# A change to a kernel

A Trainium2 kernel in raw Bass. Each change is traced through the code before it is run; then its result is given, and at the end why.

## The inputs

From the reference program:

~~~python
kernel_name = 'mk_early_fusion_d1_tok_img1024_r4_230333'
~~~

The reference program's inputs, by name, type and shape:

~~~text
x: float32 [64, 3, 96, 96]
txt: float32 [64, 32, 256]
L0_tok_W_lin: float32 [256, 768]
L0_tok_b_lin: float32 [256]
L0_tok_class_token: float32 [1, 1, 256]
L0_tok_position_embeddings: float32 [1, 37, 256]
L0_attn_W_dq: float32 [256, 64]
L0_attn_W_uq: float32 [64, 256]
L0_attn_q_ln_g: float32 [64]
L0_attn_q_ln_b: float32 [64]
L0_attn_W_dkv: float32 [256, 64]
L0_attn_W_ukv: float32 [64, 512]
L0_attn_kv_ln_g: float32 [64]
L0_attn_kv_ln_b: float32 [64]
L0_attn_W_o: float32 [256, 256]
L0_ffn_w12: float32 [8, 1024, 256]
L0_ffn_w3: float32 [8, 256, 512]
L0_ffn_gate_w: float32 [8, 256]
~~~

## The kernel

This version passes the check below. Parts that the changes do not touch are left out, as marked.

~~~python
import concourse.bass as bass
from concourse import mybir
from contextlib import ExitStack
P = 128
BATCH, IMG, TXT = 64, 36, 32
S = 1 + IMG + TXT
TOKENS = BATCH * S
TOKEN_TILES = -(-TOKENS // P)
PADDED = TOKEN_TILES * P
D = 256
F = 768
FK = F // P
DK = D // P
IMG_TOKENS = BATCH * IMG
PER_TILE = P // IMG
# ... lines 16 to 24 stand in the diff
HID = 512
HK = HID // P
TILES = (TOKENS * TOP - E) // P + E
OUT_ROWS = TOKENS + P
# ... lines 29 to 35 stand in the diff
    ACT = mybir.ActivationFunctionType
    AX = mybir.AxisListType
    h_rows = nc.dram_tensor("h_rows", [PADDED, D], fp32, kind="Internal").ap()
    normed_rows = nc.dram_tensor("normed_rows", [PADDED, D], fp32, kind="Internal").ap()
    ctx = ExitStack()
    with ctx:
        def sem(name):
            return ctx.enter_context(nc.semaphore(name))
        def sb(stack, name, shape, dt=fp32):
            return stack.enter_context(nc.sbuf_tensor(name, shape, dt))
        def ps(stack, name, shape, dt=fp32):
            return stack.enter_context(nc.psum_tensor(name, shape, dt))
        W3 = sb(ctx, "W3", [P, E * HK * D])
        W12 = [sb(ctx, "W12_0", [P, E * 2 * HID])]
        scores_all = sb(ctx, "scores_all", [P, TOKEN_TILES, E])
        ident = sb(ctx, "ident", [P, P])
        consts_ready = sem("consts_ready")
        pads_cleared = sem("pads_cleared")
        until_gate(nc, sb, ps, sem, locals())
        route_and_experts(nc, ctx, sb, ps, sem, locals())
def until_gate(nc, sb, ps, sem, env):
    with ExitStack() as ctx:
# ... lines 58 to 64 stand in the diff
        minus_half = sb(ctx, "minus_half", [P, 2])
        zero_rows = sb(ctx, "zero_rows", [P, D])
# ... lines 67 to 74 stand in the diff
        attention(nc, sb, ps, sem, env)
        output(nc, sb, ps, sem, env)
def after(eng, semaphore, value):
    if not (isinstance(value, int) and value <= 0):
        eng.wait_ge(semaphore, value)
def run_steps(eng, body, head, end, total, cycle=2):
    def peeled(n, count):
        body(n, n % cycle, lambda k: 0 <= n - k < count)
    for n in range(head):
        peeled(n, total)
    assert (end - head) % UNROLL == 0 and UNROLL % cycle == 0
    with eng.Fori(0, (end - head) // UNROLL) as i:
        for j in range(UNROLL):
            body(i * UNROLL + (head + j), (head + j) % cycle, lambda k: True)
    return peeled
def parity_count(unit, s, par):
    return 16 * unit * (s // 2 + 1) if isinstance(s, int) else (s - par + 2) * (8 * unit)
def row_of(rows, t):
    if isinstance(t, int):
# ... lines 94 to 104 stand in the diff
        w_lin_sb = sb(ctx, "w_lin_sb", [P, FK, D])
        patch_sb = [sb(ctx, f"patch_sb{n}", [P, FK * EMB]) for n in range(3)]
        emb_sb = [sb(ctx, f"emb_sb{n}", [EMB, D]) for n in range(2)]
        base_sb = sb(ctx, "base_sb", [EMB, D])
        img_pos_sb = sb(ctx, "img_pos_sb", [EMB, D])
        cls_sb = sb(ctx, "cls_sb", [BATCH, D])
        cls_pos_sb = sb(ctx, "cls_pos_sb", [BATCH, D])
        ps_emb = [ps(ctx, f"ps_emb{n}", [P, 512])[0:EMB, 0:D] for n in range(2)]
        patch_in = [sem(f"patch_in{n}") for n in range(3)]
        w_lin_in, small_in, base_in = sem("w_lin_in"), sem("small_in"), sem("base_in")
        emb_mm, emb_added = sem("emb_mm"), sem("emb_added")
# ... lines 116 to 122 stand in the diff
        @block.sync
        def _(sp):
            sp.dma_start(w_lin_sb[:, :, :], env["w_lin"].rearrange("(k p) d -> p k d", p=P)).then_inc(w_lin_in, 16)
            for t in range(IMG_TILES):
                n = batches(t) * IMG
                if t >= 3:
                    sp.wait_ge(emb_mm, t - 2)
                at = t * FK * EMB
                sp.dma_start(patch_sb[t % 3][:, 0:FK * n], patches[:, at:at + FK * n]).then_inc(patch_in[t % 3], 16)
                if t == 1:
                    sp.dma_start(w_down_sb[:, :, :],
# ... lines 134 to 146 stand in the diff
                                 env["gate"].rearrange("(k p) e -> p k e", p=P)).then_inc(small_in, 16)
# ... lines 148 to 177 stand in the diff
                act.wait_ge(emb_added, t + 1)
                for n in range(batches(t)):
                    act.dma_start(by_batch[t * PER_TILE + n, 1:1 + IMG, :],
                                  emb_sb[t % 2][n * IMG:(n + 1) * IMG, :]).then_inc(emb_stored[t % 2], 16)
            act.wait_ge(rows_laid, 32)
            for n in range(2):
                act.wait_ge(emb_stored[n], 16 * sum(batches(t) for t in range(n, IMG_TILES, 2)))
        @block.vector
        def _(dve):
            dve.wait_ge(base_in, 16 * (PER_TILE + 3))
            dve.tensor_tensor(base_sb[:, :], base_sb[:, :], img_pos_sb[:, :], ALU.add).then_inc(base_ready, 1)
            dve.tensor_tensor(cls_sb[:, :], cls_sb[:, :], cls_pos_sb[:, :], ALU.add).then_inc(base_ready, 1)
            dve.wait_ge(base_ready, 2)
            for t in range(IMG_TILES):
                n = batches(t) * IMG
                dve.wait_ge(emb_mm, t + 1)
                if t >= 2:
                    dve.wait_ge(emb_stored[t % 2], 16 * PER_TILE * (t // 2))
                dve.tensor_tensor(emb_sb[t % 2][0:n, :], ps_emb[t % 2][0:n, :], base_sb[0:n, :],
# ... lines 197 to 202 stand in the diff
                pe.wait_ge(patch_in[t % 3], 16 * (t // 3 + 1))
                if t >= 2:
                    pe.wait_ge(emb_added, t - 1)
                for k in range(FK):
                    mm = pe.matmul(ps_emb[t % 2][0:n, :], patch_sb[t % 3][:, k * n:(k + 1) * n], w_lin_sb[:, k, :],
                                   start=(k == 0), stop=(k == FK - 1))
                mm.then_inc(emb_mm, 1)
def compress(nc, sb, ps, sem, env):
    ALU, ACT = env["ALU"], env["ACT"]
    h_rows, rows, ident, minus_half, w_down_sb, gamma_sb, beta_sb, c_t = (
        env[n] for n in ("h_rows", "rows", "ident", "minus_half", "w_down_sb", "gamma_sb", "beta_sb", "c_t"))
    with ExitStack() as ctx:
# ... lines 215 to 233 left out
        N = TOKEN_TILES
        HEAD, ALL = 7, N + 4
        END = HEAD + (N - HEAD) // UNROLL * UNROLL
        block = ctx.enter_context(nc.Block())
        def run(eng, body):
            peeled = run_steps(eng, body, HEAD, END, N, cycle=4)
# ... lines 240 to 242 left out
        def _(sp):
            def body(s, quarter, active):
                par = quarter % 2
                if active(0):
                    if not isinstance(s, int) or s >= 2:
                        sp.wait_ge(loaded[par], parity_count(1, s - 2, par))
                    src = h_rows[s * P:(s + 1) * P, :] if isinstance(s, int) else h_rows[bass.ds(s * P, P), :]
                    sp.dma_start(row_of(rows, s), src).then_inc(loaded[par], 16)
# ... lines 251 to 253 left out
            def body(s, quarter, active):
                par = quarter % 2
                if active(0):
                    pool.wait_ge(mv1_done, s + 1)
                    after(pool, xn_ready, s - 1)
                    pool.tensor_tensor(rstd1[par][:, :], mv1[par][:, 1:2], minus_half[:, 0:1], ALU.pow).then_inc(rstd1_done, 1)
                if active(2):
                    pool.wait_ge(mv_c_done, s - 1)
                    after(pool, cn_ready, s - 3)
                    pool.tensor_tensor(rstd_c[par][:, :], mv_c[par][:, :, 1], minus_half[:, :], ALU.pow).then_inc(rstd_c_done, 1)
# ... lines 264 to 266 left out
            def body(s, quarter, active):
                par = quarter % 2
                if active(1):
                    act.wait_ge(xt_done, s)
                    after(act, down_done, s - 2)
                    act.activation(xn_t[1 - par][:, :, :], ps_xt[1 - par], ACT.Copy).then_inc(xt_copied, 1)
                if active(4):
                    act.wait_ge(ct_done, s - 3)
                    b = s - 4
                    dst = c_t[:, b * P:(b + 1) * P] if isinstance(b, int) else c_t[:, bass.ds(b * P, P)]
                    act.activation(dst, ps_ct[par], ACT.Identity, bias=beta_sb[:, 0:1],
                                   scale=gamma_sb[:, 0:1]).then_inc(ct_copied, 1)
            run(act, body)
        @block.tensor
        def _(pe):
            def body(s, quarter, active):
# ... lines 283 to 294 left out
                if active(1):
# ... lines 296 to 299 left out
                    mm.then_inc(xt_done, 1)
            run(pe, body)
        @block.vector
        def _(dve):
            def body(s, quarter, active):
# ... lines 305 to 309 left out
                if active(1):
                    dve.wait_ge(rstd1_done, s)
                    after(dve, xt_done, s - 2)
                    dve.tensor_scalar(xn[1 - par][:, :], row_of(rows, s - 1), mv1[1 - par][:, 0:1],
                                      rstd1[1 - par][:, 0:1], ALU.subtract, ALU.mult).then_inc(xn_ready, 1)
# ... lines 315 to 325 left out
                if active(0):
                    dve.tensor_scalar(mv1[par][:, 1:2], mv1[par][:, 1:2], EPS, None, ALU.add).then_inc(mv1_done, 1)
# ... lines 328 to 331 left out
                if active(3):
                    dve.wait_ge(rstd_c_done, s - 2)
                    after(dve, ct_done, s - 4)
                    for n in range(2):
                        last = dve.tensor_scalar(cn[1 - par][:, n * PROJ:(n + 1) * PROJ],
                                                 ps_down[(quarter - 3) % 4][:, n * PROJ:(n + 1) * PROJ], mv_c[1 - par][:, n, 0:1],
                                                 rstd_c[1 - par][:, n:n + 1], ALU.subtract, ALU.mult)
                    last.then_inc(cn_ready, 1)
                if active(2):
                    dve.wait_ge(aggr_c, s - 1)
                    dve.tensor_scalar(mv_c[par][:, :, 1], mv_c[par][:, :, 1], EPS, None, ALU.add).then_inc(mv_c_done, 1)
# ... lines 343 to 586 stand in the diff
    normed_rows = env["normed_rows"]
    out, rows, scores_all, ident, minus_half, w_o_sb, gate_sb, o_t = (
        env[n] for n in ("out", "rows", "scores_all", "ident", "minus_half", "w_o_sb", "gate_sb", "o_t"))
    with ExitStack() as ctx:
        o_tile = [sb(ctx, f"o_tile{n}", [P, DK, P]) for n in range(2)]
# ... lines 592 to 600 left out
        o_ready, wo_done, h_out_ready = sem("o_tile_ready"), sem("wo_done"), sem("h_out_ready")
# ... lines 602 to 608 left out
        N = TOKEN_TILES
        HEAD, ALL = 7, N + 4
        END = HEAD + (N - HEAD) // UNROLL * UNROLL
        block = ctx.enter_context(nc.Block())
        def run(eng, body):
            peeled = run_steps(eng, body, HEAD, END, N)
# ... lines 615 to 617 left out
        def _(sp):
            def body(s, par, active):
                if active(1):
                    sp.wait_ge(h_out_ready, s)
                    b = s - 1
                    dst = out[b * P:(b + 1) * P, :] if isinstance(b, int) else out[bass.ds(b * P, P), :]
                    sp.dma_start(dst, h_out[1 - par][:, :]).then_inc(h_stored[1 - par], 16)
                if active(2):
                    sp.wait_ge(xn2_ready, s - 1)
                    b = s - 2
                    dst = normed_rows[b * P:(b + 1) * P, :] if isinstance(b, int) else normed_rows[bass.ds(b * P, P), :]
                    sp.dma_start(dst, xn2[par][:, :]).then_inc(xn2_stored[par], 16)
# ... lines 630 to 635 left out
            def body(s, par, active):
                if active(1):
                    pool.wait_ge(mv2_done, s)
                    after(pool, xn2_ready, s - 2)
                    pool.tensor_tensor(rstd2[1 - par][:, :], mv2[1 - par][:, 1:2], minus_half[:, 0:1], ALU.pow).then_inc(rstd2_done, 1)
# ... lines 641 to 643 left out
            def body(s, par, active):
                if active(0):
                    after(act, wo_done, s - 1)
                    src = o_t[:, :, s * P:(s + 1) * P] if isinstance(s, int) else o_t[:, :, bass.ds(s * P, P)]
                    act.activation(o_tile[par][:, :, :], src, ACT.Copy).then_inc(o_ready, 1)
                if active(3):
                    act.wait_ge(x2t_done, s - 2)
                    after(act, gate_done, s - 4)
                    act.activation(xn2_t[1 - par][:, :, :], ps_x2t[1 - par], ACT.Copy).then_inc(x2t_copied, 1)
# ... lines 653 to 707 left out
def route_and_experts(nc, outer, sb, ps, sem, env):
    fp32, i32, ALU, ACT, AX = env["fp32"], env["i32"], env["ALU"], env["ACT"], env["AX"]
    out, normed_rows, scores_all, ident = (env[n] for n in ("out", "normed_rows", "scores_all", "ident"))
    NT = TOKEN_TILES
    ctx = ExitStack()
    with ctx:
        W12 = [*env["W12"], sb(ctx, "W12_1", [P, E * 2 * HID])]
        tie_rank = sb(ctx, "tie_rank", [P, E])
        before = sb(ctx, "before", [P, P])
# ... lines 717 to 719 left out
        first = [sb(ctx, f"first{n}", [P, NT, E]) for n in range(TOP)]
# ... lines 721 to 757 left out
        weight = [sb(ctx, f"weight{n}", [P, 1]) for n in range(2)]
# ... lines 759 to 767 left out
        W3 = env["W3"]
# ... lines 769 to 784 left out
        HEAD, END, ALL = 8, TILES - 4, TILES + 2
# ... lines 786 to 957 left out
            def body(s, par, active):
                if active(0):
                    act.wait_ge(xt_done, s + 1)
                    after(act, h_done, s - 1)
                    act.activation(x_t[par][:, :, :], ps_xt[:, :, :], ACT.Copy).then_inc(xt_copied, 1)
                if active(2):
                    act.wait_ge(ht_done, s - 1)
                    act.activation(hidden_t[0][:, :, :], ps_ht[:, :, :], ACT.Copy).then_inc(ht_copied, 1)
                if active(1):
                    act.wait_ge(h_done, s)
                    after(act, hidden_ready, s - 1)
                    act.activation(gated[:, :], ps_h[1 - par][:, 0, :], ACT.Silu).then_inc(silu_done, 1)
# ... lines 970 to 973 left out
        def _(pe):
# ... lines 975 to 990 left out
            def body(s, par, active):
# ... lines 992 to 995 left out
                if active(0):
                    pe.wait_ge(x_loaded[par], 16 * (s // 2 + 1) if isinstance(s, int) else (s - par + 2) * 8)
                    after(pe, xt_copied, s)
                    for k in range(DK):
                        mm = pe.transpose(ps_xt[:, k, :], x_in[par][:, k * P:(k + 1) * P], ident[:, :])
                    mm.then_inc(xt_done, 1)
                if active(2):
                    pe.wait_ge(hidden_ready, s - 1)
                    for c in range(HK):
                        mm = pe.transpose(ps_ht[:, c, :], hidden[par][:, c * P:(c + 1) * P], ident[:, :])
                    mm.then_inc(ht_done, 1)
                if active(1):
# ... lines 1008 to 1010 left out
                    for half in range(2):
                        for k in range(DK):
                            mm = pe.matmul(ps_h[1 - par][:, half, :], x_t[1 - par][:, k, :],
                                           W12[k][:, bass.ds(up_expert * (2 * HID) + half * HID, HID)],
                                           start=(k == 0), stop=(k == DK - 1))
                    mm.then_inc(h_done, 1)
                if active(2):
# ... lines 1018 to 1020 left out
                    for c in range(HK):
                        mm = pe.matmul(ps_y[:, 0:D], hidden_t[0][:, c, :],
                                       W3[:, bass.ds(down_expert * (HK * D) + c * D, D)],
                                       start=(c == 0), stop=(c == HK - 1))
                    mm.then_inc(y_done, 1)
            def expert_of(t):
                at = tile_expert_i[0:1, t:t + 1] if isinstance(t, int) else tile_expert_i[0:1, bass.ds(t, 1)]
                return pe.value_load(at, min_val=0, max_val=E - 1)
            peeled = run_steps(pe, body, HEAD, END, TILES)
            for s in range(END, ALL):
                peeled(s, TILES)
def kernel(**inputs):
# ... lines 1033 to 1036 left out
    a = {k: np.asarray(v) for k, v in inputs.items()}
    side = 16
    grid = 6
    x = a["x"].reshape(BATCH, 3, grid, side, grid, side)
# ... lines 1041 to 1046 stand in the diff
        "w_lin": a["L0_tok_W_lin"].T,
        "b_lin": a["L0_tok_b_lin"].reshape(1, D),
        "cls": a["L0_tok_class_token"].reshape(1, D),
        "pos": a["L0_tok_position_embeddings"].reshape(1 + IMG, D),
# ... lines 1051 to 1058 stand in the diff
        "gate": a["L0_ffn_gate_w"].T,
    }
    arrays = {k: np.ascontiguousarray(v) for k, v in arrays.items()}
# ... lines 1062 to 1064 left out
    build(nc, out=out, **args)
    r = run_bass_kernel_spmd(nc, [arrays], core_ids=[0])
    return r.results[0]["out"][0:TOKENS].reshape(BATCH, S, D)
~~~

## The check

Each version is built for the chip and then run in the instruction-level simulator with its race detector on. The run must end, and the outputs must be finite and agree with the reference within bounds. A version can fail by a data race, a semaphore race, a deadlock, NaN or inf, wrong values, a read of memory that it has not written, or a refusal by the build. The simulator fills memory that was never written with NaN and refuses most reads of bytes that still belong to an earlier tile. The race detector takes semaphore waits and drains, with what follows from them, as order. Queue order serves between TensorE's matmuls and transposes, except in the row-tile case below; on another engine it does not order a compute instruction's write after an earlier compute instruction's read, whatever the distance. It also counts as data races, when nothing orders them, two engines on one PSUM bank and 32-partition quadrant, reads included; two matmuls from different row tiles of one tiling mode into one bank and quadrant; and two Pool instructions in which different Q7 cores both read or both write the same 16 partitions, the cores being counted from each operand's start partition. A wait on an engine's compute instruction covers its earlier compute instructions. Most reads of SBUF or PSUM bytes last written under another tensor's name are refused, padding included.

## Change 1, to the kernel above

~~~diff
--- before.py
+++ after.py
@@ -16,9 +16,14 @@
 EMB = PER_TILE * IMG
 IMG_TILES = -(-BATCH // PER_TILE)
 HEADS, DH = 16, 16
-GROUPS = 4
-UNITS = HEADS // GROUPS
 PAIR = 2 * S
+PAIRS = HEADS // 2
+ROWS = 8
+SLOTS = -(-S // ROWS)
+KEYS = [3 * ROWS, 6 * ROWS, S]
+OFFSETS = [3 * sum(KEYS[:k]) for k in range(3)]
+WIDTH = 3 * sum(KEYS)
+REACH = S + SLOTS * ROWS
 PROJ = D // 4
 E = 8
 TOP = 2
@@ -29,7 +34,7 @@
 EPS = 1e-5
 UNROLL = 8
 MASKED = -1e30
-def build(nc, patches, txt, w_lin, b_lin, cls, pos, w_down, gamma, beta, w_uq, w_ukv, w_o, w12, w3, gate, out):
+def build(nc, patches, txt, w_lin, b_lin, cls, pos, w_down, gamma, beta, w_uq, w_uk, w_uv, w_o, w12, w3, gate, out):
     fp32 = mybir.dt.float32
     i32 = mybir.dt.int32
     ALU = mybir.AluOpType
@@ -58,7 +63,7 @@
         w_down_sb = sb(ctx, "w_down_sb", [P, DK, P])
         gamma_sb = sb(ctx, "gamma_sb", [P, 1])
         beta_sb = sb(ctx, "beta_sb", [P, 1])
-        w_qk = [sb(ctx, f"w_qk{n}", [P, UNITS, P]) for n in range(2)]
+        absorbed = sb(ctx, "absorbed", [P, PAIRS, P])
         w_v = sb(ctx, "w_v", [P, D])
         w_o_sb = sb(ctx, "w_o_sb", [P, DK, D])
         gate_sb = sb(ctx, "gate_sb", [P, DK, E])
@@ -67,8 +72,8 @@
         c_t = sb(ctx, "c_t", [P, PADDED])
         rows = sb(ctx, "rows", [P, TOKEN_TILES, D])
         o_t = sb(ctx, "o_t", [P, DK, PADDED])
-        k_diag = sb(ctx, "k_diag", [P, UNITS, GROUPS, PAIR])
-        v_sb = [sb(ctx, f"v_sb{n}", [S, HEADS, DH + 1]) for n in range(2)]
+        v_sb = [sb(ctx, f"v_sb{n}", [S, HEADS // 2, 4, DH]) for n in range(4)]
+        p_t = [sb(ctx, f"p_t{n}", [S, SLOTS * P]) for n in range(2)]
         env = {**env, **locals()}
         embed(nc, sb, ps, sem, env)
         compress(nc, sb, ps, sem, env)
@@ -94,11 +99,11 @@
         return rows[:, t, 0:D]
     return rows[:, bass.ds(t, 1), 0:D].rearrange("p a d -> p (a d)")
 def embed(nc, sb, ps, sem, env):
-    ALU = env["ALU"]
+    ALU, ACT = env["ALU"], env["ACT"]
     patches, txt, h_rows, ident = (env[n] for n in ("patches", "txt", "h_rows", "ident"))
-    w_down_sb, gamma_sb, beta_sb, w_qk, w_v, w_o_sb, gate_sb, minus_half, o_t, k_diag, v_sb = (
-        env[n] for n in ("w_down_sb", "gamma_sb", "beta_sb", "w_qk", "w_v", "w_o_sb", "gate_sb", "minus_half",
-                         "o_t", "k_diag", "v_sb"))
+    w_down_sb, gamma_sb, beta_sb, absorbed, w_v, w_o_sb, gate_sb, minus_half, o_t, v_sb, p_t = (
+        env[n] for n in ("w_down_sb", "gamma_sb", "beta_sb", "absorbed", "w_v", "w_o_sb",
+                         "gate_sb", "minus_half", "o_t", "v_sb", "p_t"))
     consts_ready, zero_rows = env["consts_ready"], env["zero_rows"]
     by_batch = h_rows[0:TOKENS, :].rearrange("(b s) d -> b s d", s=S)
     with ExitStack() as ctx:
@@ -116,7 +121,11 @@
         emb_stored = [sem(f"emb_stored{n}") for n in range(2)]
         base_ready, rows_laid, zeros_made = sem("base_ready"), sem("rows_laid"), sem("zeros_made")
         rows_padded = sem("rows_padded")
-        SMALL = 8
+        SMALL = 6
+        wq_heads = sb(ctx, "wq_heads", [DH, HEADS, PROJ])
+        wk_heads = sb(ctx, "wk_heads", [DH, HEADS, PROJ])
+        ps_absorbed = [ps(ctx, f"ps_absorbed{n}", [P, 512])[0:PROJ, :] for n in range(2)]
+        heads_in, absorbed_done, absorbed_copied = sem("heads_in"), sem("absorbed_done"), sem("absorbed_copied")
         block = ctx.enter_context(nc.Block())
         def batches(t):
             return min(PER_TILE, BATCH - t * PER_TILE)
@@ -134,13 +143,8 @@
                                  env["w_down"].rearrange("(k p) d -> p k d", p=P)).then_inc(small_in, 16)
                     sp.dma_start(gamma_sb[:, :], env["gamma"]).then_inc(small_in, 16)
                     sp.dma_start(beta_sb[:, :], env["beta"]).then_inc(small_in, 16)
-                    sp.wait_ge(zeros_made, 3)
-                    spread = [w[:, :, :].rearrange("p u (g d) -> p (u g) d", g=GROUPS) for w in w_qk]
-                    sp.dma_start(spread[0][0:PROJ, :, 0:DH],
-                                 env["w_uq"].rearrange("p (h d) -> p h d", d=DH)).then_inc(small_in, 16)
-                    sp.dma_start(spread[1][PROJ:P, :, 0:DH],
-                                 env["w_ukv"][:, 0:D].rearrange("p (h d) -> p h d", d=DH)).then_inc(small_in, 16)
-                    sp.dma_start(w_v[PROJ:P, :], env["w_ukv"][:, D:2 * D]).then_inc(small_in, 16)
+                    sp.wait_ge(zeros_made, 1)
+                    sp.dma_start(w_v[PROJ:P, :], env["w_uv"]).then_inc(small_in, 16)
                     sp.dma_start(w_o_sb[:, :, :],
                                  env["w_o"].rearrange("(k p) d -> p k d", p=P)).then_inc(small_in, 16)
                     sp.dma_start(gate_sb[:, :, :],
@@ -148,30 +152,36 @@
             sp.wait_ge(small_in, 16 * SMALL)
         @block.gpsimd
         def _(pool):
-            for w in w_qk:
-                pool.memset(w[:, :, :], 0.0).then_inc(zeros_made, 1)
             pool.memset(w_v[0:PROJ, :], 0.0).then_inc(zeros_made, 1)
             pool.memset(zero_rows[:, :], 0.0).then_inc(zeros_made, 1)
             pool.memset(minus_half[:, :], -0.5).then_inc(consts_ready, 1)
-            for n in range(2):
-                pool.memset(v_sb[n][:, :, :], 1.0).then_inc(consts_ready, 1)
-            pool.memset(k_diag[:, :, :, :], 0.0).then_inc(consts_ready, 1)
             pool.memset(o_t[:, :, TOKENS:PADDED], 0.0).then_inc(consts_ready, 1)
             pool.memset(ident[:, :], 0.0).then_inc(consts_ready, 1)
-            pool.wait_ge(consts_ready, 6)
+            pool.wait_ge(consts_ready, 3)
             pool.affine_select(out=ident[:, :], in_=ident[:, :], compare_op=ALU.not_equal, fill=1.0, base=0,
                                pattern=[[-1, P]], channel_multiplier=1).then_inc(consts_ready, 1)
-            pool.wait_ge(zeros_made, 4)
+            for n in range(4):
+                pool.memset(v_sb[n][:, :, :, :], 0.0).then_inc(consts_ready, 1)
+            for n in range(2):
+                pool.memset(p_t[n][:, :], 0.0).then_inc(consts_ready, 1)
+            pool.memset(absorbed[PROJ:P, :, :], 0.0).then_inc(consts_ready, 1)
+            pool.wait_ge(zeros_made, 2)
             pool.dma_start(h_rows[TOKENS:PADDED, :], zero_rows[0:PADDED - TOKENS, 0:D]).then_inc(rows_padded, 16)
             pool.wait_ge(rows_padded, 16)
         @block.scalar
         def _(act):
+            act.dma_start(wq_heads[:, :, :], env["w_uq"]).then_inc(heads_in, 16)
+            act.dma_start(wk_heads[:, :, :], env["w_uk"]).then_inc(heads_in, 16)
             act.dma_start(base_sb[:, :], env["b_lin"].to_broadcast([EMB, D])).then_inc(base_in, 16)
             for n in range(PER_TILE):
                 act.dma_start(img_pos_sb[n * IMG:(n + 1) * IMG, :], env["pos"][1:1 + IMG, :]).then_inc(base_in, 16)
             act.dma_start(cls_sb[:, :], env["cls"].to_broadcast([BATCH, D])).then_inc(base_in, 16)
             act.dma_start(cls_pos_sb[:, :], env["pos"][0:1, :].to_broadcast([BATCH, D])).then_inc(base_in, 16)
             act.dma_start(by_batch[:, 1 + IMG:S, :], txt.rearrange("(b t) d -> b t d", t=TXT)).then_inc(rows_laid, 16)
+            for n in range(2):
+                act.wait_ge(absorbed_done, n + 1)
+                act.activation(absorbed[0:PROJ, n * (PAIRS // 2):(n + 1) * (PAIRS // 2), :],
+                               ps_absorbed[n].rearrange("p (h d) -> p h d", d=P), ACT.Copy).then_inc(absorbed_copied, 1)
             act.wait_ge(base_ready, 2)
             act.dma_start(by_batch[:, 0, :], cls_sb[:, :]).then_inc(rows_laid, 16)
             for t in range(IMG_TILES):
@@ -197,6 +207,12 @@
                                   ALU.add).then_inc(emb_added, 1)
         @block.tensor
         def _(pe):
+            pe.wait_ge(heads_in, 32)
+            for h in range(HEADS):
+                mm = pe.matmul(ps_absorbed[h // PAIRS][:, (h % PAIRS) * PROJ:(h % PAIRS + 1) * PROJ], wq_heads[:, h, :],
+                               wk_heads[:, h, :], start=True, stop=True)
+                if h % PAIRS == PAIRS - 1:
+                    mm.then_inc(absorbed_done, 1)
             pe.wait_ge(w_lin_in, 16)
             for t in range(IMG_TILES):
                 n = batches(t) * IMG
@@ -343,244 +359,248 @@
             run(dve, body)
 def attention(nc, sb, ps, sem, env):
     ALU, ACT, AX = env["ALU"], env["ACT"], env["AX"]
-    w_qk, w_v, c_t, o_t, k_diag, v_sb, ident = (
-        env[n] for n in ("w_qk", "w_v", "c_t", "o_t", "k_diag", "v_sb", "ident"))
+    absorbed, w_v, c_t, o_t, v_sb, p_t, ident = (
+        env[n] for n in ("absorbed", "w_v", "c_t", "o_t", "v_sb", "p_t", "ident"))
     with ExitStack() as ctx:
-        c_pair = [sb(ctx, f"c_pair{n}", [P, PAIR]) for n in range(2)]
-        q_t = sb(ctx, "q_t", [P, UNITS, PAIR])
-        scores = [sb(ctx, f"scores{n}", [S, HEADS, S]) for n in range(2)]
-        probs = [sb(ctx, f"probs{n}", [S, HEADS, S]) for n in range(2)]
-        zeros_out = sb(ctx, "zeros_out", [S, HEADS, S])
-        row_max = sb(ctx, "row_max", [S, HEADS])
-        p_t = [sb(ctx, f"p_t{n}", [S, GROUPS * S]) for n in range(2)]
-        inv_sum = sb(ctx, "inv_sum", [S, HEADS])
-        o_norm = sb(ctx, "o_norm", [S, HEADS, DH])
-        ps_scores = ps(ctx, "ps_scores", [P, UNITS, 512])
+        c_pair = [sb(ctx, f"c_pair{n}", [P, REACH]) for n in range(2)]
+        kv_low = [sb(ctx, f"kv_low{n}", [PROJ, PAIR]) for n in range(2)]
+        g_sb = [sb(ctx, f"g_sb{n}", [P, PAIRS, REACH]) for n in range(2)]
+        blocked = sb(ctx, "blocked", [P, WIDTH])
+        key_rank = sb(ctx, "key_rank", [P, WIDTH], env["i32"])
+        lane_i = sb(ctx, "lane_i", [P, 2], env["i32"])
+        lane = sb(ctx, "lane", [P, 3])
+        masked = sb(ctx, "masked", [P, WIDTH])
+        probs = [sb(ctx, f"probs{n}", [P, WIDTH]) for n in range(4)]
+        row_max = sb(ctx, "row_max", [P, SLOTS])
+        row_sum = sb(ctx, "row_sum", [P, SLOTS])
+        inv_sum = [sb(ctx, f"inv_sum{n}", [P, SLOTS]) for n in range(2)]
+        ps_s = [ps(ctx, f"ps_s{n}", [P, 512]) for n in range(2)]
+        ps_g = [ps(ctx, f"ps_g{n}", [P, 512])[:, 0:2 * REACH].rearrange("p (h t) -> p h t", h=2) for n in range(2)]
         ps_pt = [ps(ctx, f"ps_pt{n}", [P, 512]) for n in range(2)]
-        ps_out = ps(ctx, "ps_out", [P, 512])
         ps_v = ps(ctx, "ps_v", [P, 512])[0:S, 0:D]
-        ps_o = ps_out[0:S, 0:HEADS * (DH + 1)].rearrange("p (h d) -> p h d", h=HEADS)
-        ps_ot = ps_out[:, HEADS * (DH + 1):HEADS * (DH + 1) + DK * S].rearrange("p (k s) -> p k s", k=DK)
-        pair_ready = sem("pair_ready")
-        k_copied = sem("k_copied")
-        qk_done, q_copied = sem("qk_done"), sem("q_copied")
+        ps_o = ps(ctx, "ps_o", [P, 512])[:, 0:DK * SLOTS * ROWS].rearrange("p (u q) -> p u q", u=DK)
+        pair_in = [sem(f"pair_in{n}") for n in range(2)]
+        ranks_made, lanes_made, blocked_made = sem("ranks_made"), sem("lanes_made"), sem("blocked_made")
+        g_done, g_copied = sem("g_done"), sem("g_copied")
         v_done, v_copied = sem("v_done"), sem("v_copied")
-        scores_done, scores_copied, causal_done = sem("scores_done"), sem("scores_copied"), sem("causal_done")
-        upper_copied = sem("upper_copied")
-        zero_marked, zero_masked, max_done, shifted, exp_done = (
-            sem("zero_marked"), sem("zero_masked"), sem("max_done"), sem("shifted"), sem("exp_done"))
-        pt_done, pt_copied, pv_unit = sem("pt_done"), sem("pt_copied"), sem("pv_unit")
-        inv_done, o_ready, ot_done, ot_copied = sem("inv_done"), sem("o_ready"), sem("ot_done"), sem("ot_copied")
-        HEAD, END, ALL = 8, BATCH, BATCH + 4
+        scores_done = sem("scores_done")
+        zero_marked, masked_done, max_done, shifted, exp_done = (
+            sem("zero_marked"), sem("masked_done"), sem("max_done"), sem("shifted"), sem("exp_done"))
+        sum_done, inv_done, probs_ready = sem("sum_done"), sem("inv_done"), sem("probs_ready")
+        pt_done, pt_copied = sem("pt_done"), sem("pt_copied")
+        o_done, o_copied = sem("o_done"), sem("o_copied")
+        HEAD, END, ALL = 8, BATCH, BATCH + 5
         block = ctx.enter_context(nc.Block())
         def run(eng, body):
             peeled = run_steps(eng, body, HEAD, END, BATCH, cycle=4)
             for s in range(END, ALL):
                 peeled(s, BATCH)
+        def by_slot(tile, k):
+            return tile[:, OFFSETS[k]:OFFSETS[k] + 3 * KEYS[k]].rearrange("p (j c) -> p j c", j=3)
         @block.sync
         def _(sp):
             out, zero_rows, pads_cleared = (env[n] for n in ("out", "zero_rows", "pads_cleared"))
             W3, early_in = env["W3"], sem("early_in")
-            for e in range(E):
-                sp.dma_start(W3[:, e * HK * D:(e + 1) * HK * D].rearrange("p (c d) -> p c d", c=HK),
-                             env["w3"][e].rearrange("(c p) d -> p c d", p=P)).then_inc(early_in, 16)
-                sp.dma_start(env["W12"][0][:, e * 2 * HID:(e + 1) * 2 * HID],
-                             env["w12"][e, 0:P, :]).then_inc(early_in, 16)
+            def load_pair(m, buf):
+                whole = c_t[:, m * PAIR:m * PAIR + REACH] if isinstance(m, int) else c_t[:, bass.ds(m * PAIR, REACH)]
+                keys = (c_t[PROJ:P, m * PAIR:(m + 1) * PAIR] if isinstance(m, int)
+                        else c_t[PROJ:P, bass.ds(m * PAIR, PAIR)])
+                sp.dma_start(c_pair[buf][:, :], whole).then_inc(pair_in[buf], 16)
+                sp.dma_start(kv_low[buf][:, :], keys).then_inc(pair_in[buf], 16)
+            load_pair(0, 0)
+            load_pair(1, 1)
+            for m in range(2, BATCH // 2):
+                sp.wait_ge(v_done, 2 * m - 2)
+                load_pair(m, m % 2)
+                if m < 2 + E:
+                    e = m - 2
+                    sp.dma_start(W3[:, e * HK * D:(e + 1) * HK * D].rearrange("p (c d) -> p c d", c=HK),
+                                 env["w3"][e].rearrange("(c p) d -> p c d", p=P)).then_inc(early_in, 16)
+                    sp.dma_start(env["W12"][0][:, e * 2 * HID:(e + 1) * 2 * HID],
+                                 env["w12"][e, 0:P, :]).then_inc(early_in, 16)
             sp.wait_ge(early_in, 16 * E * 2)
             sp.dma_start(out[PADDED:OUT_ROWS, :], zero_rows[0:OUT_ROWS - PADDED, 0:D]).then_inc(pads_cleared, 16)
             sp.wait_ge(pads_cleared, 16)
         @block.gpsimd
         def _(pool):
-            masked = pool.to_reg(MASKED)
+            pool.iota(lane_i[:, 0:1], pattern=[[0, 1]], base=0, channel_multiplier=1).then_inc(ranks_made, 1)
+            for k in range(3):
+                pool.iota(by_slot(key_rank, k), pattern=[[-ROWS, 3], [1, KEYS[k]]], base=-3 * ROWS * k,
+                          channel_multiplier=0).then_inc(ranks_made, 1)
             def body(s, quarter, active):
                 par = quarter % 2
-                if active(0) and par == 0:
-                    after(pool, v_done, s - 2)
-                    src = c_t[:, s * S:s * S + PAIR] if isinstance(s, int) else c_t[:, bass.ds(s * S, PAIR)]
-                    pool.tensor_copy(c_pair[quarter // 2][:, :], src).then_inc(pair_ready, 2)
-                if active(1):
-                    copied = s if isinstance(s, int) else pool.to_reg(s)
-                    pool.wait_ge(env["consts_ready"], 7)
-                    pool.wait_ge(scores_copied, copied)
-                    sc = scores[1 - par]
-                    pool.affine_select(out=sc[:, :, :], in_=sc[:, :, :], compare_op=ALU.is_ge, fill=masked, base=0,
-                                       pattern=[[0, HEADS], [-1, S]], channel_multiplier=1).then_inc(causal_done, 1)
+                if active(3):
+                    b = s - 3
+                    inverted = b + 1 if isinstance(b, int) else pool.to_reg(b + 1)
+                    pool.wait_ge(inv_done, inverted)
+                    x = probs[(quarter - 3) % 4]
+                    for k in range(3):
+                        last = pool.tensor_tensor(
+                            by_slot(x, k), by_slot(x, k),
+                            inv_sum[1 - par][:, 3 * k:3 * k + 3].unsqueeze(2).to_broadcast([P, 3, KEYS[k]]), ALU.mult)
+                    last.then_inc(probs_ready, 1)
             run(pool, body)
-        def key_block(eng_copy, g):
-            part = slice(32 * g, 32 * g + 32)
-            return eng_copy(k_diag[part, :, g, :].rearrange("p (a u) s -> p a u s", a=2),
-                            ps_scores[part, 2:4, 0:2 * PAIR].rearrange("p a (u s) -> p a u s", u=2))
-        ON_ACT = 3
         @block.scalar
         def _(act):
             def body(s, quarter, active):
                 par = quarter % 2
-                def copy_turned(u):
-                    n = (s - 3) * UNITS + u
+                def copy_projected(k):
+                    n = 2 * s + k
+                    act.wait_ge(g_done, n + 1)
+                    if k == 0 and par == 0:
+                        after(act, scores_done, s - 2)
+                    act.activation(g_sb[quarter // 2][:, 4 * par + 2 * k:4 * par + 2 * k + 2, :], ps_g[k],
+                                   ACT.Copy).then_inc(g_copied, 1)
+                def copy_turned(k):
+                    n = (s - 4) * 3 + k
                     act.wait_ge(pt_done, n + 1)
-                    after(act, pv_unit, n - 1)
-                    act.activation(p_t[u % 2][:, :], ps_pt[u % 2][0:S, 0:GROUPS * S], ACT.Copy).then_inc(pt_copied, 1)
-                def copy_scores(units):
-                    act.activation(scores[1 - par][:, units.start * GROUPS:units.stop * GROUPS, :]
-                                   .rearrange("p (u g) s -> p u (g s)", g=GROUPS),
-                                   ps_scores[0:S, units, 0:GROUPS * S], ACT.Copy).then_inc(
-                                       upper_copied if units.start else scores_copied, 1)
-                def copy_keys(first, last):
-                    for g in range(first, min(last, ON_ACT)):
-                        key_block(lambda o, i: act.activation(o, i, ACT.Copy), g).then_inc(k_copied, 1)
-                if active(3):
+                    if k == 0:
+                        after(act, o_done, s - 5)
+                    bank = (par + k) % 2
+                    act.activation(p_t[par][0:KEYS[k], 3 * k * P:(3 * k + 3) * P], ps_pt[bank][0:KEYS[k], 0:3 * P],
+                                   ACT.Copy).then_inc(pt_copied, 1)
+                if active(4):
                     copy_turned(0)
-                if active(1):
-                    act.wait_ge(scores_done, (s - 1) * 2 + 1)
-                    after(act, shifted, s - 2)
-                    copy_scores(slice(2, 4))
-                if active(3):
                     copy_turned(1)
+                if active(0):
+                    copy_projected(0)
+                if active(4):
+                    copy_turned(2)
+                if active(0):
+                    copy_projected(1)
+                if active(2):
+                    act.wait_ge(v_done, s - 1)
+                    after(act, o_done, s - 5)
+                    act.activation(v_sb[(quarter - 2) % 4][:, :, 0:4:3, :],
+                                   ps_v.rearrange("p (g i d) -> p g i d", i=2, d=DH), ACT.Copy).then_inc(v_copied, 1)
+                if active(2):
+                    b = s - 2
+                    act.wait_ge(shifted, b + 1)
+                    x = probs[(quarter - 2) % 4]
+                    act.activation(x[:, :], x[:, :], ACT.Exp, scale=float(DH) ** -0.5).then_inc(exp_done, 1)
                 if active(4):
                     b = s - 4
-                    act.wait_ge(ot_done, s - 3)
+                    act.wait_ge(o_done, b + 1)
                     dst = o_t[:, :, b * S:(b + 1) * S] if isinstance(b, int) else o_t[:, :, bass.ds(b * S, S)]
-                    act.activation(dst, ps_ot, ACT.Copy).then_inc(ot_copied, 1)
-                if active(1):
-                    act.wait_ge(scores_done, s * 2)
-                    copy_scores(slice(0, 2))
-                if active(0) and par == 0:
-                    act.wait_ge(qk_done, s + 1)
-                    copy_keys(0, 1)
-                if active(3):
-                    copy_turned(2)
-                if active(0) and par == 0:
-                    copy_keys(1, 2)
-                if active(3):
-                    copy_turned(3)
-                if active(0) and par == 0:
-                    copy_keys(2, GROUPS)
-                    act.wait_ge(qk_done, s + 2)
-                    act.activation(q_t[:, :, :].rearrange("p (a u) s -> p a (u s)", a=2), ps_scores[:, 0:2, 0:2 * PAIR],
-                                   ACT.Copy).then_inc(q_copied, 2)
-                if active(2):
-                    act.wait_ge(shifted, s - 1)
-                    act.activation(probs[par][:, :, :], probs[par][:, :, :], ACT.Exp,
-                                   scale=float(DH) ** -0.5).then_inc(exp_done, 1)
-                if active(1):
-                    act.wait_ge(v_done, s)
-                    after(act, pv_unit, (s - 2) * UNITS)
-                    act.activation(v_sb[1 - par][:, :, 0:DH], ps_v.rearrange("p (h d) -> p h d", h=HEADS),
-                                   ACT.Copy).then_inc(v_copied, 1)
+                    act.activation(dst, ps_o[:, :, 0:S], ACT.Copy).then_inc(o_copied, 1)
             run(act, body)
         @block.tensor
         def _(pe):
             def body(s, quarter, active):
                 par = quarter % 2
-                at = (1 - par) * S
-                def score(u):
-                    if u == 2:
-                        pe.wait_ge(q_copied, s + par)
-                        pe.wait_ge(k_copied, (s + par) * 2)
-                        after(pe, scores_copied, s - 1)
-                    mm = pe.matmul(ps_scores[0:S, u, 0:GROUPS * S], q_t[:, u, at:at + S], k_diag[:, u, :, at:at + S],
-                                   start=True, stop=True)
-                    if u in (1, 3):
-                        mm.then_inc(scores_done, 1)
+                def scores():
+                    b, buf, at = s - 2, (quarter - 2) % 4 // 2, par * S
+                    pe.wait_ge(g_copied, s * 2 - 2 if par else s * 2)
+                    after(pe, masked_done, b - 1)
+                    for j in range(SLOTS):
+                        k = j // 3
+                        col = OFFSETS[k] + (j % 3) * KEYS[k]
+                        for o in range(2):
+                            half = slice(o * PROJ, (o + 1) * PROJ)
+                            keys = kv_low[buf][:, at:at + KEYS[k]] if o == 0 else c_pair[buf][half, at:at + KEYS[k]]
+                            mm = pe.matmul(ps_s[par][half, col:col + KEYS[k]],
+                                           g_sb[buf][half, :, at + ROWS * j:at + ROWS * j + ROWS], keys,
+                                           start=True, stop=True)
+                    mm.then_inc(scores_done, 1)
+                def project(k):
+                    if k == 0 and par == 0:
+                        pe.wait_ge(pair_in[quarter // 2], 32 * (s // 4 + 1) if isinstance(s, int) else (s - quarter + 4) * 8)
+                    after(pe, g_copied, 2 * s + k - 1)
+                    for h in range(2):
+                        mm = pe.matmul(ps_g[k][:, h, :], absorbed[:, 4 * par + 2 * k + h, :], c_pair[quarter // 2][:, :],
+                                       start=True, stop=True)
+                    mm.then_inc(g_done, 1)
                 def values():
-                    after(pe, v_copied, s - 1)
-                    pe.matmul(ps_v, c_pair[(quarter - 1) % 4 // 2][:, at:at + S], w_v[:, :], start=True, stop=True).then_inc(v_done, 1)
-                def turn_output():
-                    pe.wait_ge(o_ready, s - 3)
-                    for k in range(DK):
-                        mm = pe.transpose(ps_ot[:, k, :],
-                                          o_norm[:, k * (P // DH):(k + 1) * (P // DH), :].rearrange("p h d -> p (h d)"),
-                                          ident[0:S, 0:S])
-                    mm.then_inc(ot_done, 1)
-                def turn(u):
-                    n = (s - 3) * UNITS + u
-                    if u == 0:
-                        pe.wait_ge(exp_done, s - 2)
+                    at = par * S
+                    after(pe, v_copied, s - 2)
+                    pe.matmul(ps_v, c_pair[(quarter - 2) % 4 // 2][:, at:at + S], w_v[:, :], start=True,
+                              stop=True).then_inc(v_done, 1)
+                def turn(k):
+                    n = (s - 4) * 3 + k
+                    if k == 0:
+                        pe.wait_ge(probs_ready, s - 3)
                     after(pe, pt_copied, n - 1)
-                    for g in range(GROUPS):
-                        mm = pe.transpose(ps_pt[u % 2][0:S, g * S:(g + 1) * S], probs[1 - par][:, u * GROUPS + g, :],
-                                          ident[0:S, 0:S])
+                    for j in range(3):
+                        at = OFFSETS[k] + j * KEYS[k]
+                        mm = pe.transpose(ps_pt[(par + k) % 2][0:KEYS[k], j * P:(j + 1) * P],
+                                          probs[quarter % 4][:, at:at + KEYS[k]], ident[:, :])
                     mm.then_inc(pt_done, 1)
-                def times_v(u):
-                    n = (s - 3) * UNITS + u
-                    if u == 0:
-                        pe.wait_ge(v_copied, s - 2)
-                        after(pe, o_ready, s - 3)
-                        after(pe, ot_copied, s - 3)
-                    pe.wait_ge(pt_copied, n + 1)
-                    for g in range(GROUPS):
-                        mm = pe.matmul(ps_o[:, u * GROUPS + g, :], p_t[u % 2][:, g * S:(g + 1) * S],
-                                       v_sb[1 - par][:, u * GROUPS + g, :], start=True, stop=True)
-                    mm.then_inc(pv_unit, 1)
-                def project(n):
-                    if n == 1:
-                        pe.wait_ge(pair_ready, s + 2)
-                        after(pe, upper_copied, s)
-                    else:
-                        after(pe, scores_copied, s)
-                    for u in range(UNITS):
-                        mm = pe.matmul(ps_scores[:, 2 * n + u // 2, (u % 2) * PAIR:(u % 2 + 1) * PAIR],
-                                       w_qk[n][:, u, :], c_pair[quarter // 2][:, :], start=True, stop=True)
-                    mm.then_inc(qk_done, 1)
-                if active(1):
-                    score(2)
-                if active(3):
+                def times_v():
+                    b = s - 4
+                    pe.wait_ge(v_copied, b + 1)
+                    pe.wait_ge(pt_copied, 3 * b + 3)
+                    after(pe, o_copied, b)
+                    turned = p_t[par][:, :].rearrange("k (j c q) -> k j c q", j=SLOTS, q=ROWS)
+                    for u in range(DK):
+                        for i in range(2):
+                            for g in range(4):
+                                mm = pe.matmul(ps_o[32 * g:32 * g + 32, u, :],
+                                               v_sb[quarter % 4][:, 4 * u + g, 2 * i:2 * i + 2, :],
+                                               turned[:, :, PAIRS * i + 4 * u + g, :],
+                                               start=(i == 0), stop=(i == 1))
+                    mm.then_inc(o_done, 1)
+                if active(2):
+                    scores()
+                if active(4):
                     turn(0)
-                if active(1):
-                    score(3)
-                if active(3):
                     turn(1)
+                if active(0):
+                    project(0)
                 if active(4):
-                    turn_output()
-                if active(1):
-                    score(0)
+                    turn(2)
+                if active(0):
+                    project(1)
+                if active(2):
                     values()
-                    score(1)
-                if active(0) and par == 0:
-                    project(1)
-                if active(3):
-                    times_v(0)
-                    turn(2)
-                if active(3):
-                    times_v(1)
-                    turn(3)
-                if active(0) and par == 0:
-                    project(0)
-                if active(3):
-                    times_v(2)
-                    times_v(3)
+                if active(4):
+                    times_v()
             run(pe, body)
         @block.vector
         def _(dve):
+            dve.wait_ge(ranks_made, 4)
+            dve.tensor_scalar(lane_i[:, 1:2], lane_i[:, 0:1], 3, None, ALU.arith_shift_right).then_inc(lanes_made, 1)
+            dve.tensor_copy(lane[:, 0:1], lane_i[:, 0:1]).then_inc(lanes_made, 1)
+            dve.wait_ge(lanes_made, 2)
+            dve.tensor_copy(lane[:, 1:2], lane_i[:, 1:2]).then_inc(lanes_made, 1)
+            dve.wait_ge(lanes_made, 3)
+            dve.scalar_tensor_tensor(lane[:, 2:3], lane[:, 1:2], -float(ROWS), lane[:, 0:1], ALU.mult,
+                                     ALU.add).then_inc(lanes_made, 1)
+            dve.wait_ge(lanes_made, 4)
+            dve.tensor_scalar(blocked[:, :], key_rank[:, :], lane[:, 2:3], None, ALU.is_gt).then_inc(blocked_made, 1)
+            dve.wait_ge(blocked_made, 1)
             def body(s, quarter, active):
                 par = quarter % 2
                 if active(2):
-                    dve.wait_ge(causal_done, s - 1)
-                    dve.tensor_scalar(zeros_out[:, :, :], scores[par][:, :, :], 0.0, MASKED, ALU.is_equal,
-                                      ALU.mult).then_inc(zero_marked, 1)
-                if active(4):
-                    dve.wait_ge(pv_unit, (s - 3) * UNITS)
-                    dve.reciprocal(inv_sum[:, :], ps_o[:, :, DH]).then_inc(inv_done, 1)
-                    dve.wait_ge(inv_done, s - 3)
-                    after(dve, ot_done, s - 4)
-                    dve.tensor_tensor(o_norm[:, :, :], ps_o[:, :, 0:DH],
-                                      inv_sum[:, :].unsqueeze(2).to_broadcast([S, HEADS, DH]),
-                                      ALU.mult).then_inc(o_ready, 1)
-                if active(2):
-                    dve.wait_ge(zero_marked, s - 1)
-                    dve.tensor_tensor(scores[par][:, :, :], scores[par][:, :, :], zeros_out[:, :, :],
-                                      ALU.add).then_inc(zero_masked, 1)
-                    dve.wait_ge(zero_masked, s - 1)
-                    dve.tensor_reduce(row_max[:, :], scores[par][:, :, :], AX.X, ALU.max).then_inc(max_done, 1)
-                    dve.wait_ge(max_done, s - 1)
-                    after(dve, pt_done, (s - 3) * UNITS)
-                    dve.tensor_tensor(probs[par][:, :, :], scores[par][:, :, :],
-                                      row_max[:, :].unsqueeze(2).to_broadcast([S, HEADS, S]),
-                                      ALU.subtract).then_inc(shifted, 1)
-                if active(0) and par == 0:
-                    dve.wait_ge(qk_done, s + 1)
-                    for g in range(ON_ACT, GROUPS):
-                        key_block(dve.tensor_copy, g).then_inc(k_copied, 1)
+                    b, x = s - 2, probs[(quarter - 2) % 4]
+                    dve.wait_ge(scores_done, b + 1)
+                    dve.scalar_tensor_tensor(masked[:, :], ps_s[par][:, 0:WIDTH], 0.0, blocked[:, :], ALU.is_equal,
+                                             ALU.max).then_inc(zero_marked, 1)
+                if active(3):
+                    b3, x3 = s - 3, probs[(quarter - 3) % 4]
+                    dve.wait_ge(exp_done, b3 + 1)
+                    for k in range(3):
+                        last = dve.tensor_reduce(row_sum[:, 3 * k:3 * k + 3], by_slot(x3, k), AX.X, ALU.add)
+                    last.then_inc(sum_done, 1)
+                if active(2):
+                    dve.wait_ge(zero_marked, b + 1)
+                    after(dve, pt_done, (s - 5) * 3)
+                    dve.scalar_tensor_tensor(x[:, :], masked[:, :], MASKED, ps_s[par][:, 0:WIDTH], ALU.mult,
+                                             ALU.add).then_inc(masked_done, 1)
+                if active(3):
+                    dve.wait_ge(sum_done, b3 + 1)
+                    after(dve, probs_ready, s - 4)
+                    dve.reciprocal(inv_sum[1 - par][:, :], row_sum[:, :]).then_inc(inv_done, 1)
+                if active(2):
+                    dve.wait_ge(masked_done, b + 1)
+                    for k in range(3):
+                        last = dve.tensor_reduce(row_max[:, 3 * k:3 * k + 3], by_slot(x, k), AX.X, ALU.max)
+                    last.then_inc(max_done, 1)
+                    dve.wait_ge(max_done, b + 1)
+                    for k in range(3):
+                        last = dve.tensor_tensor(by_slot(x, k), by_slot(x, k),
+                                                 row_max[:, 3 * k:3 * k + 3].unsqueeze(2).to_broadcast([P, 3, KEYS[k]]),
+                                                 ALU.subtract)
+                    last.then_inc(shifted, 1)
             run(dve, body)
 def output(nc, sb, ps, sem, env):
     ALU, ACT = env["ALU"], env["ACT"]
@@ -1041,6 +1061,8 @@
     patches = x.transpose(1, 3, 5, 0, 2, 4).reshape(F, IMG_TOKENS)
     def tile_of(block):
         return block.reshape(FK, P, -1).transpose(1, 0, 2).reshape(P, -1)
+    def by_dim(weight):
+        return weight.T.reshape(HEADS, DH, PROJ).transpose(1, 0, 2)
     arrays = {
         "patches": np.concatenate([tile_of(patches[:, at:at + EMB]) for at in range(0, IMG_TOKENS, EMB)], axis=1),
         "txt": a["txt"].reshape(BATCH * TXT, D),
@@ -1051,8 +1073,9 @@
         "w_down": np.concatenate([a["L0_attn_W_dq"], a["L0_attn_W_dkv"]], axis=1),
         "gamma": np.concatenate([a["L0_attn_q_ln_g"], a["L0_attn_kv_ln_g"]]).reshape(P, 1),
         "beta": np.concatenate([a["L0_attn_q_ln_b"], a["L0_attn_kv_ln_b"]]).reshape(P, 1),
-        "w_uq": a["L0_attn_W_uq"],
-        "w_ukv": a["L0_attn_W_ukv"],
+        "w_uq": by_dim(a["L0_attn_W_uq"]),
+        "w_uk": by_dim(a["L0_attn_W_ukv"][:, 0:D]),
+        "w_uv": a["L0_attn_W_ukv"][:, D:2 * D],
         "w_o": a["L0_attn_W_o"].T,
         "w12": a["L0_ffn_w12"].transpose(0, 2, 1),
         "w3": a["L0_ffn_w3"].transpose(0, 2, 1),
~~~

### Trace

1. The hunks in order.
 - Constants: S=69, ROWS=8, SLOTS=9, KEYS=[24,48,69], OFFSETS=[0,72,216], WIDTH=423, REACH=141.
 - `build` and `until_gate`: `w_uk`/`w_uv` arguments; `absorbed`, four `v_sb` and two `p_t` replace `w_qk` and `k_diag`.
 - `embed`: SMALL=6, `wq_heads`/`wk_heads`, two `ps_absorbed` banks, reordered Pool memsets, two ACT copies, 16 new matmuls.
 - `attention`: rewritten on all queues, with its own PSUM banks and semaphores.
 - `kernel`: `by_dim` reshapes for the weights.

2. Space in `embed`, bytes per partition.
 - Persistent: W3 32768, W12_0 32768, scores_all 1120, ident 512, w_down 1024, gamma and beta 8, absorbed 4096, w_v 1024, w_o 2048, gate 64, minus_half 8, zero_rows 1024, c_t 17920, rows 35840, o_t 35840, v_sb 8192, p_t 9216. Sum 183472.
 - Local: w_lin 6144, patches 7776, emb 2048, four 1024s, heads 8192. Sum 28256.
 - The total is 211728. The Trainium skill's SBUF page leaves about 208 KiB, so it fits by about 1,100 bytes. Attention adds 23264, giving 206736. PSUM there: ps_s 2, ps_g 2, ps_pt 2, ps_v 1, ps_o 1, eight banks.

3. `embed` counts. SMALL: w_down, gamma, beta, w_v, w_o, gate make 6. `heads_in` 32 is two DMAs. `consts_ready` 3 is minus_half, o_t, ident. `zeros_made` 2 is w_v and zero_rows. Each wait needs every increment issued so far. Absorbed algebra: `lhsT` is [16,64] of wq and `rhs` [16,64] of wk, giving query-latent by key-latent, eight heads of 64 in a 512-column bank. ACT reads bank 0 after `absorbed_done` 1 while PE is in bank 1. The counts close.

4. Pool neighbours in `embed`. After `pool.wait_ge(consts_ready, 3)` the queue issues `affine_select` on `ident[:, :]`, four `v_sb` memsets, two memsets `p_t[n][:, :]` on 69 partitions, then `pool.memset(absorbed[PROJ:P, :, :], 0.0)`. The next wait, `zeros_made` 2, comes after that memset and covers only w_v and zero_rows. Does a start at partition 64 matter?
 The check counts cores from each operand's start partition. In the affine_select (start 0) cores 4 to 7 write partitions 64 to 127, and in each p_t memset core 4 writes 64 to 68. In the absorbed memset (start 64) core 0 writes 64 to 79 and core 3 writes 112 to 127. So different cores both write the same 16-partition groups, and no wait stands between. The Trainium skill's GPSIMD page says consecutive Pool instructions are no barrier between cores, so queue order does not help. The byte ranges differ, but the stated rule names partitions, not bytes, and includes read with read, which a byte hazard would not. Read literally, this is a counted data race on every schedule. The other Pool operands visible in `embed` start at 0.

5. Pair loads. `load_pair(m)` waits `v_done` 2m-2: m=2 waits 2, m=31 waits 60. Pair m-2 is batches 2m-4 and 2m-3, and `values` follows `scores` and `project` on PE, so all readers of c_pair and kv_low are covered. The last read of c_t ends at 31·138+141=4419, below 4480. `project` waits 32·(s//4+1): two DMAs of 16 per load. It closes.

6. g buffers. `project(k)` at s waits `g_copied` 2s+k-1, the previous use of bank k. ACT waits `scores_done` s-2 on even s, which covers both batches of the pair two back. Scores for even b run at s=b+2 and need 2s copies; odd b needs 2s-2. For b=0, s=2: 4 copies, projects 0 to 3. For b=1, s=3: also 4. All eight head pairs are present.

7. Scores PSUM. Each j writes partitions 0 to 63 from rows 0 to 63, then 64 to 127 from rows 64 to 127. Could two row tiles meet in one quadrant? Quadrants 0 and 1 belong to the first, 2 and 3 to the second, so no. Both operands start together at 0 or 64. Bank `ps_s[par]` is reused after `masked_done` b-1, which is batch b-2. Columns 0 to 422 are all written. The last query slot reaches 69+72=141, inside REACH.

8. Mask. Partition is o·64+pair·8+r; lane column 2 is partition minus 8·(partition>>3), which is r. key_rank is c-8j-24k, so `is_gt` blocks c beyond the query. Exact zeros join through `is_equal` and `max`. Each instruction has one PSUM input. Each dependent DVE step has a wait: lanes_made 2, 3, 4, then blocked_made.

9. Probabilities. At s, batch b=s-2 overwrites probs[b%4], last turned as b-4=s-6; `pt_done` (s-5)·3 covers it. row_max is rewritten after `masked_done`, which follows the former subtract. row_sum is rewritten after the former step's `max_done` wait, which follows the reciprocal; the last case, s=66, has it from s=65. inv_sum waits `probs_ready` s-4, batch s-5. Pool writes x after `inv_done`, which covers DVE's sums.

10. Turned probabilities and values. n=(s-4)·3+k has the parity of par+k, matching `ps_pt[(par + k) % 2]`; the wait n-1 is the bank's previous copy. Rows beyond KEYS[k] in p_t are zeros from the memset of the same tensor, written before any read. p_t is reused after `o_done` s-5, batch s-6. v_sb slots 0 and 3 hold heads 2g and 2g+1, slots 1 and 2 the zeros, so the two accumulating matmuls fill lanes 32g+16i. A later `start` in a quadrant clears bits only, and earlier groups there are finished. `o_copied` b guards ps_o.

11. Progress. At s, PE needs `probs_ready` s-3 from Pool step s-1, DVE needs exp from ACT step s-1, and ACT's exp needs DVE's shift of the same s, which needs only scores issued first on PE. No ring. HEAD 8, END 64 gives 7 trips; the last output is at s=67.

12. Ranking. Attention closes throughout. What remains is step 4: the partition-64 memset, unordered against Pool writes whose cores are counted from 0. It occurs in the first block on every run. The doubt is whether the detector also asks for shared bytes. The forecast is a data race reported in `embed`.

Verdict before the run: it fails with a data race (chance of passing: 42 in 100).

### Result

The version was refused by the build.

~~~text
AssertionError: matmul: the stationary operand (lhsT) lowers to [[1128, 64], [141, 8], [1, 8]], which must be a [K, M] pattern with exactly one free dimension (got 3 dims including the partition dim); slice or rearrange lhsT so its free dims merge (the compiler back end: "RHS AP can only have one free dimension")
  line 89, in run_steps: peeled(n, total)
  line 87, in peeled: body(n, n % cycle, lambda k: 0 <= n - k < count)
  line 543, in body: scores()
  line 501, in scores: mm = pe.matmul(ps_s[par][half, col:col + KEYS[k]],
~~~

## Trying a fix

The message refuses the stationary operand of `scores()`, `g_sb[buf][half, :, at + ROWS * j:at + ROWS * j + ROWS]`. `g_sb` is `[P, PAIRS, REACH]`: row 8·141=1128, 64 partitions, eight pairs 141 apart, eight queries 1 apart. Two dims merge only if the outer step is 8. The change chose this layout. A repair needs all 64 columns under one step at either `at`, 0 or 69. Token-major `[P, REACH, PAIRS]` supplies it. The partition then becomes o·64+r·8+pair, so the lane rank must become (partition>>3) less 8 from partition 64 on, and `turned` must split each slot as head, query, pair. The `v_sb` operand already merges, 2·16 contiguous; its merge is spelled out. Step 4's partition-64 memset gets a wait.

~~~diff
--- before.py
+++ after.py
@@ -165,4 +165,5 @@
             for n in range(2):
                 pool.memset(p_t[n][:, :], 0.0).then_inc(consts_ready, 1)
+            pool.wait_ge(consts_ready, 10)
             pool.memset(absorbed[PROJ:P, :, :], 0.0).then_inc(consts_ready, 1)
             pool.wait_ge(zeros_made, 2)
@@ -365,5 +366,5 @@
         c_pair = [sb(ctx, f"c_pair{n}", [P, REACH]) for n in range(2)]
         kv_low = [sb(ctx, f"kv_low{n}", [PROJ, PAIR]) for n in range(2)]
-        g_sb = [sb(ctx, f"g_sb{n}", [P, PAIRS, REACH]) for n in range(2)]
+        g_sb = [sb(ctx, f"g_sb{n}", [P, REACH, PAIRS]) for n in range(2)]
         blocked = sb(ctx, "blocked", [P, WIDTH])
         key_rank = sb(ctx, "key_rank", [P, WIDTH], env["i32"])
@@ -450,5 +451,6 @@
                     if k == 0 and par == 0:
                         after(act, scores_done, s - 2)
-                    act.activation(g_sb[quarter // 2][:, 4 * par + 2 * k:4 * par + 2 * k + 2, :], ps_g[k],
+                    act.activation(g_sb[quarter // 2][:, :, 4 * par + 2 * k:4 * par + 2 * k + 2]
+                                   .rearrange("p t h -> p h t"), ps_g[k],
                                    ACT.Copy).then_inc(g_copied, 1)
                 def copy_turned(k):
@@ -500,5 +502,6 @@
                             keys = kv_low[buf][:, at:at + KEYS[k]] if o == 0 else c_pair[buf][half, at:at + KEYS[k]]
                             mm = pe.matmul(ps_s[par][half, col:col + KEYS[k]],
-                                           g_sb[buf][half, :, at + ROWS * j:at + ROWS * j + ROWS], keys,
+                                           g_sb[buf][half, at + ROWS * j:at + ROWS * j + ROWS, :]
+                                           .rearrange("p q h -> p (q h)"), keys,
                                            start=True, stop=True)
                     mm.then_inc(scores_done, 1)
@@ -531,11 +534,12 @@
                     pe.wait_ge(pt_copied, 3 * b + 3)
                     after(pe, o_copied, b)
-                    turned = p_t[par][:, :].rearrange("k (j c q) -> k j c q", j=SLOTS, q=ROWS)
+                    turned = p_t[par][:, :].rearrange("k (j c q h) -> k j c q h", j=SLOTS, c=2, q=ROWS, h=PAIRS)
                     for u in range(DK):
                         for i in range(2):
                             for g in range(4):
                                 mm = pe.matmul(ps_o[32 * g:32 * g + 32, u, :],
-                                               v_sb[quarter % 4][:, 4 * u + g, 2 * i:2 * i + 2, :],
-                                               turned[:, :, PAIRS * i + 4 * u + g, :],
+                                               v_sb[quarter % 4][:, 4 * u + g, 2 * i:2 * i + 2, :]
+                                               .rearrange("k i d -> k (i d)"),
+                                               turned[:, :, i, :, 4 * u + g],
                                                start=(i == 0), stop=(i == 1))
                     mm.then_inc(o_done, 1)
@@ -560,10 +564,10 @@
             dve.wait_ge(ranks_made, 4)
             dve.tensor_scalar(lane_i[:, 1:2], lane_i[:, 0:1], 3, None, ALU.arith_shift_right).then_inc(lanes_made, 1)
-            dve.tensor_copy(lane[:, 0:1], lane_i[:, 0:1]).then_inc(lanes_made, 1)
+            dve.tensor_scalar(lane[:, 0:1], lane_i[:, 0:1], float(PROJ), -float(ROWS), ALU.is_ge,
+                              ALU.mult).then_inc(lanes_made, 1)
             dve.wait_ge(lanes_made, 2)
             dve.tensor_copy(lane[:, 1:2], lane_i[:, 1:2]).then_inc(lanes_made, 1)
             dve.wait_ge(lanes_made, 3)
-            dve.scalar_tensor_tensor(lane[:, 2:3], lane[:, 1:2], -float(ROWS), lane[:, 0:1], ALU.mult,
-                                     ALU.add).then_inc(lanes_made, 1)
+            dve.tensor_tensor(lane[:, 2:3], lane[:, 1:2], lane[:, 0:1], ALU.add).then_inc(lanes_made, 1)
             dve.wait_ge(lanes_made, 4)
             dve.tensor_scalar(blocked[:, :], key_rank[:, :], lane[:, 2:3], None, ALU.is_gt).then_inc(blocked_made, 1)
~~~

Eight queries by eight pairs are now 64 contiguous columns, so the operand has one free dimension. Bytes, banks and attention counts stay as they were. The wait of 10 counts 3 constants, the select, 4 `v_sb` and 2 `p_t` memsets, all issued before it. The new risks are the permuted ACT destination and the moving operand with steps 128 and 8. The VectorE block was not yet built when the refusal came, so a hidden refusal may follow. Passing is the likelier outcome. Chance of passing: 68 in 100.

The patched version passed the check.

The run confirms that the regrouped operand builds, and that the mask and output agree with the new lane order; the patched version was not run on a chip. The patch cures the fault and keeps the change. It gives up the contiguous ScalarE destination, and the last memset no longer overlaps earlier Pool work. No run tested the `v_sb` flattening or the wait of 10 alone, so neither is proven necessary.

## Why change 1 failed

The deciding rule comes from the message: a matmul's stationary operand must be a [K, M] pattern with exactly one free dimension. Before the change the scores matmul used `q_t[:, u, at:at + S]`. The index `u` removed the middle axis and left one run of tokens. The build applies the rule, so no wait or count could have mattered.

On a chip. The build refuses this version, so no program exists and nothing reaches a chip.

The trace in hindsight. Step 7 fell short. What it says of the row tiles, banks and columns of the scores matmul holds, but it assumed the operands legal without writing out the pattern of the `g_sb` slice. Declaration and slice are both printed. The removed code gave a hint too: `turn_output` flattened its stationary operand with `rearrange("p h d -> p (h d)")`. Step 12's "Attention closes throughout" is therefore false. So is its forecast of a data race reported in `embed`, and with it the verdict's kind of failure: the build refused the version, and no run took place.

Step 4 named a Pool race at the `absorbed[PROJ:P, :, :]` memset, whose cores are counted from partition 64. That reasoning follows the stated rule, but no run tested it: the build refuses first, and the patched version puts `pool.wait_ge(consts_ready, 10)` before that memset. The space sums of step 2 recount correctly.

To carry over. When a matmul's stationary operand keeps more than one free axis, write out its [step, count] list from the tile's declared shape and check that the free dims merge into one, before tracing any ordering.
